# A change to a kernel

A Trainium2 kernel in raw Bass. Each change is traced through the code before it is run; then its result is given, and at the end why.

## The inputs

The reference program's inputs, by name, type and shape:

~~~text
L0_attn_x: float32 [4, 512, 128]
L0_attn_WQ: float32 [128, 128]
L0_attn_WK: float32 [128, 128]
L0_attn_WV: float32 [128, 128]
L0_attn_WO: float32 [128, 128]
L0_ffn_Wr: float32 [128, 8]
L0_ffn_W1: float32 [8, 128, 512]
L0_ffn_b1: float32 [8, 512]
L0_ffn_W2: float32 [8, 512, 128]
L0_ffn_b2: float32 [8, 128]
L1_attn_ln1_g: float32 [128]
L1_attn_ln1_b: float32 [128]
L1_attn_Wq: float32 [128, 1024]
L1_attn_bq: float32 [1024]
L1_attn_Wk: float32 [128, 1024]
L1_attn_bk: float32 [1024]
L1_attn_Wv: float32 [128, 1024]
L1_attn_bv: float32 [1024]
L1_attn_Wg: float32 [128, 1024]
L1_attn_bg: float32 [1024]
L1_attn_decay_logit: float32 [16]
L1_attn_Wo: float32 [1024, 128]
L1_attn_bo: float32 [128]
L1_attn_ln2_g: float32 [128]
L1_attn_ln2_b: float32 [128]
L1_attn_W1: float32 [128, 512]
L1_attn_b1: float32 [512]
L1_attn_W2: float32 [512, 128]
L1_attn_b2: float32 [128]
L1_ffn_w1_w: float32 [512, 128]
L1_ffn_w1_s: float32 [512]
L1_ffn_w2_w: float32 [512, 128]
L1_ffn_w2_s: float32 [512]
L1_ffn_h1_w: float32 [512, 512]
L1_ffn_h1_s: float32 [512]
L1_ffn_h2_w: float32 [512, 512]
L1_ffn_h2_s: float32 [512]
L1_ffn_w3_w: float32 [128, 512]
L1_ffn_w3_s: float32 [128]
~~~

## The kernel

This version passes the check below. Parts that the changes do not touch are left out, as marked.

~~~python
from contextlib import ExitStack
import concourse.bass as bass
from concourse import mybir
ALU = mybir.AluOpType
ACT = mybir.ActivationFunctionType
AXX = mybir.AxisListType.X
F32 = mybir.dt.float32
F32R = mybir.dt.float32r
BF16 = mybir.dt.bfloat16
U32 = mybir.dt.uint32
P = 128
NB = 4
TB = 4
SEQ = TB * P
NT = NB * TB
H = 16
DK = P // H
NG = 4
E = 8
TOPK = 2
CAP = int(NB * SEQ * 1.25 / E)
SLOTS = TOPK * CAP
ST = SLOTS // P
HALF = SLOTS // 2
FF = 4
LF = 8
EPS = 1e-5
DUMP = E * SLOTS
NEG = -1e30
NM = 2 * NG
MXU = (0, 1, 3, 5)
# ... lines 32 to 37 stand in the diff
_at = 0
for _name, _n in COLS:
    COL[_name] = _at
    _at += _n
# ... lines 42 to 47 stand in the diff
        def sb(name, shape, dt=F32):
            return ctx.enter_context(nc.sbuf_tensor(name, shape, dt))
        def sem(name):
            return ctx.enter_context(nc.semaphore(name))
        ps = ctx.enter_context(nc.psum_tensor("ps", [P, 8, 512], F32))
        X = sb("X", [P, NT, P])
        const = sb("const", [P, N_CONST])
        cols = sb("cols", [P, N_COLS])
        rows = sb("rows", [P, len(ROWS), P])
        ident = const[:, 0:P]
# ... lines 58 to 69 left out
        decay = sb("decay", [P, LF])
# ... lines 71 to 76 left out
        xnT = sb("xnT", [P, NB * SEQ])
        V = sb("V", [P, TB * H, 32])
        rq = sb("rq", [P, SEQ], F32R)
        rk = sb("rk", [P, SEQ], F32R)
        QS = sb("QS", [P, 2, SEQ], F32R)
        KS = sb("KS", [P, 2, SEQ], F32R)
        QM = sb("QM", [P, 2, SEQ], F32R)
# ... lines 84 to 87 left out
        O = sb("O", [P, TB, P])
        VR = sb("VR", [P, NT, P])
        OG = sb("OG", [P, SEQ])
        OT = sb("OT", [P, SEQ])
# ... lines 92 to 95 left out
        xn = sb("xn", [P, TB, P])
        wr = sb("wr", [P, E])
        xn2T = sb("xn2T", [P, SEQ])
# ... lines 99 to 116 left out
        wts = sb("wts", [P, 2 * NT])
        zero = sb("zero", [P, 10 * P])
        W1 = sb("W1", [P, 2, FF * P])
        W2 = sb("W2", [P, 2, FF, P])
        XS = sb("XS", [P, 2, ST, P])
        XST = sb("XST", [P, 2, SLOTS])
        HT = sb("HT", [P, 2, FF, SLOTS])
        YS = zero[:, :].rearrange("p (s j n) -> p s j n", s=2, n=P)
        G = HT[:, :, :, :].rearrange("p s f n -> p (s f n)")[:, 0:2 * NT * P].rearrange("p (n c) -> p n c", c=P)
        lw = {n: sb("lw_" + n, [P, LF * P]) for n in ("Wq", "Wk", "Wv", "Wg")}
        lwo = sb("lwo", [P, LF, P])
        lw1 = sb("lw1", [P, FF * P])
        lw2 = sb("lw2", [P, FF, P])
        fw1 = sb("fw1", [P, FF * P])
        fw2 = sb("fw2", [P, FF * P])
        fh1 = sb("fh1", [P, FF, FF * P])
        fh2 = sb("fh2", [P, FF, FF * P])
        fw3 = sb("fw3", [P, FF, P])
        u = VR[:, 0 * TB:1 * TB, :]
        ubo = VR[:, 1 * TB:2 * TB, :]
        r = VR[:, 2 * TB:3 * TB, :]
        rx = VR[:, 3 * TB:4 * TB, :]
        aT = sb("aT", [P, SEQ])
        vs = xnT[:, 0:0 + 2 * SEQ].rearrange("p (a n) -> p a n", a=2)
        gs = xnT[:, 2 * SEQ:2 * SEQ + 2 * SEQ].rearrange("p (a n) -> p a n", a=2)
        Vflat = V[:, :, :].rearrange("p n k -> p (n k)")
# ... lines 143 to 148 stand in the diff
        yo = sb("yo", [P, TB, P])
        xs_dram = nc.dram_tensor("xs_dram", [DUMP + TOPK * NB * SEQ, P], F32, kind="Internal").ap()
        ys_dram = nc.dram_tensor("ys_dram", [DUMP, P], F32, kind="Internal").ap()
        x_in = [sem(f"x_in{b}") for b in range(NB)]
        par_in = sem("par_in")
        w0_in = sem("w0_in")
# ... lines 155 to 177 left out
        ys_out = [sem(f"ys_out{s}") for s in range(2)]
        gathered, rows_here = sem("gathered"), sem("rows_here")
        lC = sem("lC")
        v_paced, g_paced = sem("v_paced"), sem("g_paced")
        varC, rsC, lnC = sem("varC"), sem("rsC"), sem("lnC")
        t_full, t_done = sem("t_full"), sem("t_done")
# ... lines 184 to 191 stand in the diff
        bank = [ps[:, i, :] for i in range(8)]
        tp_bank = bank[7]
        def tiles(ap):
            return ap.rearrange("p (t n) -> p t n", n=P)
        block = ctx.enter_context(nc.Block())
        @block.sync
        def _(sp):
            x_v = d["x"].rearrange("(b t p) n -> b p t n", t=TB, p=P)
            for b in range(NB):
                sp.dma_start(X[:, b * TB:(b + 1) * TB, :], x_v[b]).then_inc(x_in[b], 16)
                if b == 0:
                    sp.dma_start(const[:, :], d["const"]).then_inc(par_in, 16)
                    sp.dma_start(cols[:, :], d["cols"]).then_inc(par_in, 16)
                    for t, n in ((wq, "WQ"), (wk, "WK"), (wv, "WV"), (wo, "WO"), (wr, "Wr")):
                        sp.dma_start(t[:, :], d[n]).then_inc(w0_in, 16)
            for i, n in enumerate(("bo", "b2", "w3_s")):
                sp.dma_start(rows[:, i, :], d[n].partition_broadcast(P)).then_inc(w1_in, 16)
            for e in range(E):
                sp.dma_start(rows[:, 3 + e, :], d["eb2"][e].partition_broadcast(P)).then_inc(w1_in, 16)
# ... lines 211 to 214 left out
            for n in ("Wq", "Wk", "Wv", "Wg"):
                sp.dma_start(lw[n][:, :], d[n]).then_inc(w1_in, 16)
            sp.dma_start(lwo[:, :, :], d["Wo"].rearrange("(f p) n -> p f n", p=P)).then_inc(w1_in, 16)
            for t, n in ((lw1, "W1"), (fw1, "w1_w"), (fw2, "w2_w")):
                sp.dma_start(t[:, :], d[n]).then_inc(w1_in, 16)
            for t, n in ((lw2, "W2"), (fh1, "h1_w"), (fh2, "h2_w"), (fw3, "w3_w")):
                sp.dma_start(t[:, :, :], d[n].rearrange("(f p) n -> p f n", p=P)).then_inc(w1_in, 16)
            with sp.Fori(0, E // 2) as it:
                for s in range(2):
                    x = it * 2 + s
                    sp.wait_ge(y_full, x + 1)
                    sp.dma_start(W1[:, s, :], d["eW1"][bass.ts(x, P), :]).then_inc(ew_in[s], 16)
                    sp.dma_start(W2[:, s, :, :], d["eW2"][bass.ts(x, FF * P), :]
# ... lines 228 to 232 left out
            with sp.Fori(0, NB) as b:
                sp.wait_ge(y_out, b + 1)
                sp.dma_start(d["out"][bass.ts(b, SEQ), :].rearrange("(t p) n -> p t n", p=P),
                             yo[:, :, :]).then_inc(out_done, 16)
            sp.wait_ge(out_done, 16 * NB)
        @block.gpsimd
        def _(g):
# ... lines 240 to 253 left out
            def rsqrt(seen_sem, done_sem, value):
                g.wait_ge(seen_sem, value)
                g.tensor_tensor(rstd[:, :], veps[:, :], mhalf[:, :], ALU.pow).then_inc(done_sem, 1)
            for b in range(NB):
                rsqrt(var0, rs0, b + 1)
            g.wait_ge(zeroed, 64)
            with g.Fori(0, NB) as b:
                rsqrt(varA, rsA, b + 1)
                g.wait_ge(pos_done, b + 1)
                g.sem_inc(g_paced, 1)
                for t in range(TB):
                    for k in range(TOPK):
                        g.indirect_dma_start(
                            out=xs_dram, out_offset=bass.IndirectOffsetOnAxis(ap=posS[:, 2 * t + k:2 * t + k + 1], axis=0),
                            in_=xn[:, t, :], in_offset=None).then_inc(scattered, 16)
            g.wait_ge(ys_out[0], 16 * E // 2)
            g.wait_ge(ys_out[1], 16 * E // 2)
            def gather(b):
                for i in range(2 * TB):
                    c = b * 2 * TB + i
                    g.indirect_dma_start(
                        out=G[:, c, :], out_offset=None, in_=ys_dram,
                        in_offset=bass.IndirectOffsetOnAxis(ap=posG[:, c:c + 1], axis=0)).then_inc(gathered, 16)
# ... lines 277 to 299 stand in the diff
            act.activation(identb[:, :], const[:, 0:P], ACT.Copy).then_inc(bfc, 1)
            act.activation(maskb[:, :], const[:, P:2 * P], ACT.Copy).then_inc(bfc, 1)
            act.activation(maskTb[:, :], const[:, 2 * P:3 * P], ACT.Copy).then_inc(bfc, 1)
            act.activation(trib[:, :], tri_f, ACT.Copy).then_inc(bfc, 1)
            act.activation(decay[:, :], cols[:, COL["decay_logit"]:COL["decay_logit"] + LF], ACT.Sigmoid).then_inc(bfc, 1)
            act.wait_ge(setup, 14)
            for b in range(NB):
                act.wait_ge(tp0, b + 1)
                act.activation(xnT[:, b * SEQ:(b + 1) * SEQ], bank[b % 2], ACT.Copy).then_inc(tc0, 1)
                act.wait_ge(vp0, b + 1)
                act.activation(VR[:, b * TB:(b + 1) * TB, :], tiles(bank[2 + b % 2]), ACT.Copy).then_inc(vc0, 1)
            def round_parts(b, g):
                slot = (g * RSU) % 2
                act.wait_ge(rs_full, b * NG * RSU + g * RSU + 1)
                act.activation(rq[:, :], ps[:, 2 * slot, :], ACT.Identity).then_inc(parts, 1)
                act.activation(rk[:, :], ps[:, 2 * slot + 1, :], ACT.Identity, bias=k_one).then_inc(parts, 1)
# ... lines 316 to 318 left out
            def store_sums(b, g):
                act.wait_ge(pv_done, b * 2 * NG + 2 * g + 4)
                act.activation(OG[:, :], bank[6], ACT.Identity).then_inc(og_done, 1)
            def attention(b, tail, following):
                act.activation(V[:, :, 0:DK], VR[:, bass.ts(b, TB), :].rearrange("p t (h k) -> p (t h) k", k=DK),
                               ACT.Identity).then_inc(v_ready, 1)
                for g in range(NG):
                    if g < NG - 1:
                        round_parts(b, g + 1)
                    elif following:
                        round_parts(b + 1, 0)
                    for i in range(4):
# ... lines 331 to 333 left out
                        for j in range(TB):
                            n = hh * TB + j
                            act.wait_ge(ts_full, b * H * TB + n + 1)
                            act.activation(PT[:, i, j, j * P:SEQ], ps[:, 4 + n % 2, 0:SEQ - j * P], ACT.Exp,
                                           scale=float(DK) ** -0.5).then_inc(exp_done, 1)
# ... lines 339 to 343 left out
            act.wait_ge(vc0, NB)
            round_parts(0, 0)
            attention(0, False, True)
            with act.Fori(1, NB - 1) as b:
                attention(b, True, True)
            attention(NB - 1, True, False)
            gate_exp(NB - 1)
            with act.Fori(0, E // 2) as it:
                for s in range(2):
                    x = it * 2 + s
                    for f in range(FF):
                        act.wait_ge(h_full, x * FF + f + 1)
                        act.activation(HT[:, s, f, :].rearrange("p (a n) -> p a n", a=2),
                                       ps[:, 2 * (f % 2):2 * (f % 2) + 2, 0:HALF], ACT.Gelu,
                                       bias=cols[:, bass.ds(x * FF + (COL["eb1"] + f), 1)]).then_inc(h_done, 1)
                    act.wait_ge(y_done, x + 2)
                    act.dma_start(ys_dram[bass.ts(x, SLOTS), :].rearrange("(j p) n -> p j n", p=P),
# ... lines 361 to 398 stand in the diff
            v.sem_inc(y_full, 2)
            v.sem_inc(xt_full, 2)
            class Order:
                def __init__(self, s, n, it):
                    self.s, self.n, self.it, self.k = s, n, it, 0
                def __call__(self, ins):
                    self.k += 1
                    ins.then_inc(self.s, 1)
                    v.wait_ge(self.s, self.it * self.n + self.k)
            def ln_stats(src, link, var_s):
                v.sem_inc(v_paced, 1)
                for t in range(TB):
                    ins = v.bn_stats(stats[:, t, :], src(t))
                link(ins)
                v.sem_inc(v_paced, 1)
                for t in range(TB):
                    ins = v.bn_aggr(mv[:, t, :], stats[:, t, :])
                link(ins)
                v.tensor_scalar(veps[:, :], mv[:, :, 1], EPS, None, ALU.add).then_inc(var_s, 1)
            def ln_apply(src, dst, rs_s, value, done):
                v.wait_ge(rs_s, value)
                for t in range(TB):
                    ins = v.tensor_scalar(dst(t), src(t), mv[:, t, 0:1], rstd[:, t:t + 1], ALU.subtract, ALU.mult)
                ins.then_inc(done, 1)
            def layernorm(src, dst, link, var_s, rs_s, value, done):
                ln_stats(src, link, var_s)
                ln_apply(src, dst, rs_s, value, done)
            o0 = Order(l0, 0, 0)
            for b in range(NB):
# ... lines 428 to 430 left out
                layernorm(lambda t: X[:, b * TB + t, :], lambda t: xn[:, t, :], o0, var0, rs0, b + 1, xn0)
# ... lines 432 to 434 left out
            v.wait_ge(l0, 2 * NB + 1)
            NLA = 2 * NG
            NLT = 22
            def make_parts(b, g):
# ... lines 439 to 443 left out
                v.scalar_tensor_tensor(out=KS[:, g % 2, :], in0=rk[:, :].bitcast(F32), scalar=k_part,
                                       in1=ps[:, 2 * slot + 1, :], op0=ALU.mult, op1=ALU.add).then_inc(rs_free, 1)
# ... lines 446 to 458 left out
            def add_max(b, g):
                v.wait_ge(m_full, b * NM + MXU[g] + 1)
                v.tensor_tensor(QM[:, g % 2, :], QS[:, g % 2, :].bitcast(F32), tp_bank, ALU.add).then_inc(m_done, 1)
            def attention(b, tail, following):
                link = Order(lA, NLA, b)
                def normalise(g):
# ... lines 465 to 468 left out
                    for t in range(TB):
                        ins = v.tensor_tensor(
                            O[:, t, g * 32:(g + 1) * 32].rearrange("p (i k) -> p i k", k=DK), o[:, t, :, 0:DK],
                            rd[:, t, :].rearrange("p (i a) -> p i a", a=1).to_broadcast([P, 4, DK]), ALU.mult)
                    ins.then_inc(m_done, 1)
# ... lines 474 to 489 left out
            def tail_of(b):
# ... lines 491 to 493 left out
                def piece(name):
                    parts_of[name]()
                def turn():
                    v.wait_ge(e_full, b * 5 + 1)
                    v.tensor_copy(OT[:, :], tp_bank).then_inc(e_done, 1)
                def stats_():
                    v.wait_ge(e_full, b * 5 + 2)
                    xb = X[:, bass.ts(b, TB), :]
                    v.tensor_tensor(xb, tiles(tp_bank), xb, ALU.add).then_inc(e_done, 1)
# ... lines 503 to 507 left out
                def turn2():
                    v.wait_ge(e_full, b * 5 + 3)
                    v.tensor_copy(xn2T[:, :], tp_bank).then_inc(e_done, 1)
                def choose():
# ... lines 512 to 514 left out
                    v.sem_inc(v_paced, 1)
                    for t in range(TB):
                        ins = v.max(top[:, t, :], lg[:, t, :])
                    link(ins)
                    v.sem_inc(v_paced, 1)
                    for t in range(TB):
                        ins = v.max_index(topi[:, t, :], top[:, t, :], lg[:, t, :])
# ... lines 522 to 534 left out
                def place():
# ... lines 536 to 541 left out
                    link(v.tensor_tensor(rv, rv, slot_base.rearrange("p (a n) -> p a n", a=1).to_broadcast([P, TB, 16]), ALU.add))
                    link(v.tensor_tensor(rank[:, :, :], rank[:, :, :], oh[:, :, :], ALU.mult))
                    link(v.tensor_reduce(pos[:, :], rank[:, :, :], AXX, ALU.add))
                    db = dump_row[:, bass.ts(b, 2 * TB)]
                    v.tensor_tensor(posG[:, bass.ts(b, 2 * TB)], pos[:, :], keep[:, :], ALU.mult)
                    link(v.tensor_tensor(pos2[:, :], pos[:, :], db, ALU.subtract))
                    link(v.tensor_tensor(pos2[:, :], pos2[:, :], keep[:, :], ALU.mult))
                    v.tensor_tensor(posS[:, :], pos2[:, :], db, ALU.add).then_inc(pos_done, 1)
                    v.wait_ge(ex_done, b + 1)
                    link(v.tensor_scalar(w1t[:, :], ex[:, :], 1.0, None, ALU.add))
                    link(v.reciprocal(w1t[:, :], w1t[:, :]))
                    wb = wts[:, bass.ts(b, 2 * TB)].rearrange("p (t k) -> p t k", k=2)
                    kb = keep[:, :].rearrange("p (t k) -> p t k", k=2)
                    v.tensor_tensor(wb[:, :, 0], w1t[:, :], kb[:, :, 0], ALU.mult)
                    link(v.tensor_tensor(w1t[:, :], w1t[:, :], ex[:, :], ALU.mult))
                    v.tensor_tensor(wb[:, :, 1], w1t[:, :], kb[:, :, 1], ALU.mult).then_inc(e_done, 1)
                    assert link.k == NLT, link.k
                parts_of = {"turn": turn, "stats": stats_, "norm": norm, "turn2": turn2, "choose": choose, "place": place}
                return piece
# ... lines 561 to 564 left out
            with v.Fori(1, NB - 1) as b:
                attention(b, tail_of(b - 1), True)
            attention(NB - 1, tail_of(NB - 2), False)
            last = tail_of(NB - 1)
# ... lines 569 to 571 left out
            with v.Fori(0, E // 2) as it:
                for s in range(2):
                    x = it * 2 + s
                    v.wait_ge(xt_full, x + 3)
                    v.tensor_copy(XST[:, s, 0:512], bank[6])
                    v.tensor_copy(XST[:, s, 512:SLOTS], bank[7][:, 0:P]).then_inc(xt_done, 1)
                    v.wait_ge(y_full, x + 3)
                    v.wait_ge(ys_out[s], it * 16)
# ... lines 580 to 640 stand in the diff
            pe.wait_ge(w0_in, 80)
            for b in range(NB):
                pe.wait_ge(xn0, b + 1)
                if b >= 2:
                    pe.wait_ge(tc0, b - 1)
                for t in range(TB):
                    mm = pe.transpose(bank[b % 2][:, t * P:(t + 1) * P], xn[:, t, :], ident)
                mm.then_inc(tp0, 1)
# ... lines 649 to 651 left out
                for t in range(TB):
                    c = (b * TB + t) * P
                    mm = pe.matmul(bank[2 + b % 2][:, t * P:(t + 1) * P], xnT[:, c:c + P], wv[:, :], start=True, stop=True)
                mm.then_inc(vp0, 1)
            pe.wait_ge(setup, 14)
            pe.wait_ge(bfc, 4)
            pe.wait_ge(vc0, NB)
            def tail_of(b):
                def piece(name):
                    if name == "turn":
                        for t in range(TB):
                            mm = pe.transpose(tp_bank[:, t * P:(t + 1) * P], O[:, t, :], ident)
                    elif name == "wo":
                        pe.wait_ge(e_done, b * 5 + 1)
                        for t in range(TB):
                            mm = pe.matmul(tp_bank[:, t * P:(t + 1) * P], OT[:, t * P:(t + 1) * P], wo[:, :],
                                           start=True, stop=True)
                    elif name == "turn2":
                        pe.wait_ge(xnA, b + 1)
                        for t in range(TB):
                            mm = pe.transpose(tp_bank[:, t * P:(t + 1) * P], xn[:, t, :], ident)
                    elif name == "logits":
                        pe.wait_ge(e_done, b * 5 + 3)
                        for t in range(TB):
                            mm = pe.matmul(tp_bank[:, t * E:(t + 1) * E], xn2T[:, t * P:(t + 1) * P], wr[:, :],
                                           start=True, stop=True)
                    else:
                        pe.wait_ge(oh_done, b + 1)
                        pe.wait_ge(e_done, b * 5 + 4)
                        for t in range(TB):
                            c = slice(t * 16, (t + 1) * 16)
                            pe.matmul(tp_bank[:, c], trib[:, :], ohb[:, 2 * t:2 * t + 2, :].rearrange("p k e -> p (k e)"),
                                      start=True, stop=False)
                            mm = pe.matmul(tp_bank[:, c], onesb[:, :], seenb[:, t, :], start=False, stop=True)
                    mm.then_inc(e_full, 1)
# ... lines 687 to 697 left out
            def row_scores(b, g, n):
# ... lines 699 to 702 left out
                for a in range(2):
# ... lines 704 to 706 left out
                    mm = pe.matmul(ps[:, 2 * s + a, t * P:(t + 1) * P], identb[:, :], maskb[:, :],
                                   start=False, stop=True)
                mm.then_inc(rs_full, 1)
            def attention(b, tail, following):
# ... lines 711 to 714 left out
                def turn_max(g):
# ... lines 716 to 720 left out
                    mm.then_inc(m_full, 1)
# ... lines 722 to 729 left out
                def values(g, p, js):
# ... lines 731 to 735 left out
                    for j in js:
                        for i in (2 * p, 2 * p + 1):
                            mm = pe.matmul(bank[6][32 * i:32 * i + 32, j * P:SEQ], V[:, j * H + g * 4 + i, :],
                                           PT[:, i, j, j * P:SEQ], start=(j == 0), stop=(j == TB - 1),
                                           skip_group_check=True)
                    if TB - 1 in js:
                        mm.then_inc(pv_done, 1)
                def turn_out(g):
                    claim(OU[g], (3, 5, 5, 5)[g])
                    pe.wait_ge(og_done, b * NG + g + 1)
                    for t in range(TB):
                        mm = pe.transpose(tp_bank[:, t * P:(t + 1) * P], OG[:, t * P:(t + 1) * P], ident)
                    mm.then_inc(m_full, 1)
                def piece(m, e, name):
                    if tail:
                        claim(m, e)
                        tail(name)
# ... lines 753 to 779 left out
            with pe.Fori(1, NB - 1) as b:
                attention(b, tail_of(b - 1), True)
            attention(NB - 1, tail_of(NB - 2), False)
            last = tail_of(NB - 1)
            pe.wait_ge(m_done, NB * NM)
            for name in ("turn", "wo", "turn2", "logits", "ranks"):
                last(name)
            pe.wait_ge(m_done, NB * NM)
            pe.wait_ge(e_done, NB * 5)
            with pe.Fori(0, E // 2) as it:
                for s in range(2):
# ... lines 791 to 793 left out
                    for j in range(ST):
                        mm = pe.transpose(bank[6 + j // 4][:, (j % 4) * P:(j % 4 + 1) * P], XS[:, s, j, :], ident)
                    mm.then_inc(xt_full, 1)
                    pe.wait_ge(xt_done, x + 2)
                    pe.wait_ge(ew_in[s], it * 32 + 32)
                    for f in range(FF):
                        pe.wait_ge(h_done, x * FF + f + 1)
                        for a in range(2):
                            mm = pe.matmul(ps[:, 2 * (f % 2) + a, 0:HALF], W1[:, s, f * P:(f + 1) * P],
                                           XST[:, s, a * HALF:(a + 1) * HALF], start=True, stop=True)
                        mm.then_inc(h_full, 1)
                    pe.wait_ge(h_done, x * FF + FF + 2)
                    pe.wait_ge(y_done, x + 1)
                    for j in range(ST):
                        for f in range(FF):
                            mm = pe.matmul(bank[4 + j // 4][:, (j % 4) * P:(j % 4 + 1) * P], HT[:, s, f, j * P:(j + 1) * P],
                                           W2[:, s, f, :], start=(f == 0), stop=(f == FF - 1))
# ... lines 811 to 863 stand in the diff
    later = i[None, :] > i[:, None]
    c = np.zeros((P, N_CONST), np.float32)
    c[:, 0:P] = np.eye(P)
    c[:, P:2 * P] = np.where(later, NEG, 0.0)
    c[:, 2 * P:3 * P] = np.where(later.T, NEG, 0.0)
# ... lines 869 to 885 left out
def kernel(**inputs):
# ... lines 887 to 890 left out
    col = lambda x: x.reshape(-1, P).T
    dec = np.repeat(a["L1_attn_decay_logit"], LF * P // H)
# ... lines 893 to 895 left out
    arrays = {
        "x": a["L0_attn_x"].reshape(NT * P, P),
        "const": shape_constants(),
        "cols": np.concatenate([col(p) for p in parts], axis=1),
# ... lines 900 to 914 left out
~~~

## The check

Each version is built for the chip and then run in the instruction-level simulator with its race detector on. The run must end, and the outputs must be finite and agree with the reference within bounds. A version can fail by a data race, a semaphore race, a deadlock, NaN or inf, wrong values, a read of memory that it has not written, or a refusal by the build. The simulator fills memory that was never written with NaN and refuses most reads of bytes that still belong to an earlier tile. The race detector takes semaphore waits and drains, with what follows from them, as order. Queue order serves between TensorE's matmuls and transposes, except in the row-tile case below; on another engine it does not order a compute instruction's write after an earlier compute instruction's read, whatever the distance. It also counts as data races, when nothing orders them, two engines on one PSUM bank and 32-partition quadrant, reads included; two matmuls from different row tiles of one tiling mode into one bank and quadrant; and two Pool instructions in which different Q7 cores both read or both write the same 16 partitions, the cores being counted from each operand's start partition. A wait on an engine's compute instruction covers its earlier compute instructions. Most reads of SBUF or PSUM bytes last written under another tensor's name are refused, padding included.

## Change 1, to the kernel above

~~~diff
--- before.py
+++ after.py
@@ -32,6 +32,7 @@
 OU = (2, 4, 6, 7)
 RSU = 1 + 2 * TB
 N_CONST = 4 * P + 16 + 2 * NT + 8 + 3
+TURN2_AT = 5
 COLS = [("ln1_g", 1), ("ln1_b", 1), ("ln2_g", 1), ("ln2_b", 1), ("bq", LF), ("bk", LF), ("bv", LF), ("bg", LF),
         ("decay_logit", LF), ("b1", FF), ("w1_s", FF), ("w2_s", FF), ("h1_s", FF), ("h2_s", FF), ("eb1", E * FF)]
 COL = {}
@@ -42,6 +43,10 @@
 N_COLS = _at
 ROWS = ["bo", "b2", "w3_s"] + [f"eb2_{e}" for e in range(E)]
 ROW = {n: i for i, n in enumerate(ROWS)}
+def TURN(b):
+    return b * 3 + 3 if isinstance(b, int) and b == NB - 1 else b * 3 + 4
+def VAR(b):
+    return b * 4 + 4 if isinstance(b, int) and b == NB - 1 else b * 4 + 6
 def build(nc, d):
     ctx = ExitStack()
     with ctx:
@@ -143,6 +148,9 @@
         kv = OG[:, :]
         st = Vflat[:, 0:0 + 2 * SEQ].rearrange("p (a n) -> p a n", a=2)
         qg = Vflat[:, 2 * SEQ:2 * SEQ + 2 * SEQ].rearrange("p (a n) -> p a n", a=2)
+        xp = O[:, :, :]
+        aT2 = xn2T[:, :]
+        sl = XST[:, :, 0:SEQ]
         oT = PT[:, 0:2, :, :].rearrange("p i j n -> p (i j) n")
         hA = PT[:, 2, :, :]
         hB = PT[:, 3, :, :]
@@ -184,8 +192,9 @@
         qkvg = sem("qkvg")
         v_done, k_done, g_done, q_done = sem("v_done"), sem("k_done"), sem("g_done"), sem("q_done")
         o_ready = sem("o_ready")
-        row_full = sem("row_full")
-        add_in, add_done = sem("add_in"), sem("add_done")
+        lP, lE = sem("lP"), sem("lE")
+        row_full, row_done = sem("row_full"), sem("row_done")
+        u_in, ubo_done, rx_in, rx_done = sem("u_in"), sem("ubo_done"), sem("rx_in"), sem("rx_done")
         hid_full, hid_done = sem("hid_full"), sem("hid_done")
         a_full, sl_done, a_done = sem("a_full"), sem("sl_done"), sem("a_done")
         y_out, out_done = sem("y_out"), sem("out_done")
@@ -277,23 +286,43 @@
             def gather_end(b):
                 g.wait_ge(gathered, 16 * 2 * TB * (b + 1))
                 g.sem_inc(rows_here, 1)
+            def add_bo(c):
+                g.wait_ge(u_in, c + 1)
+                g.tensor_tensor(ubo[:, :, :], u[:, :, :],
+                                rows[:, ROW["bo"]:ROW["bo"] + 1, :].to_broadcast([P, TB, P]), ALU.add).then_inc(ubo_done, 1)
+            def add_b2(c):
+                g.wait_ge(rx_in, c + 1)
+                g.tensor_tensor(rx[:, :, :], rx[:, :, :],
+                                rows[:, ROW["b2"]:ROW["b2"] + 1, :].to_broadcast([P, TB, P]), ALU.add).then_inc(rx_done, 1)
             gather(0)
             gather_end(0)
-            for b in range(NB):
-                rsqrt(varC, rsC, b * 4 + 1)
-                rsqrt(varC, rsC, b * 4 + 2)
-                g.wait_ge(add_in, b * 2 + 1)
-                g.tensor_tensor(ubo[:, :, :], u[:, :, :],
-                                rows[:, ROW["bo"]:ROW["bo"] + 1, :].to_broadcast([P, TB, P]), ALU.add).then_inc(add_done, 1)
-                if b < NB - 1:
-                    gather(b + 1)
-                rsqrt(varC, rsC, b * 4 + 3)
-                g.wait_ge(add_in, b * 2 + 2)
-                g.tensor_tensor(rx[:, :, :], u[:, :, :],
-                                rows[:, ROW["b2"]:ROW["b2"] + 1, :].to_broadcast([P, TB, P]), ALU.add).then_inc(add_done, 1)
-                if b < NB - 1:
-                    gather_end(b + 1)
-                rsqrt(varC, rsC, b * 4 + 4)
+            rsqrt(varC, rsC, 1)
+            rsqrt(varC, rsC, 2)
+            add_bo(0)
+            gather(1)
+            gather_end(1)
+            rsqrt(varC, rsC, 3)
+            rsqrt(varC, rsC, 4)
+            gather(2)
+            gather(3)
+            rsqrt(varC, rsC, 5)
+            add_b2(0)
+            add_bo(1)
+            gather_end(2)
+            gather_end(3)
+            def layer1(b, attn, prep):
+                rsqrt(varC, rsC, VAR(b))
+                if attn:
+                    rsqrt(varC, rsC, VAR(b) + 1)
+                    add_b2(b + 1)
+                if prep:
+                    rsqrt(varC, rsC, VAR(b) + 2)
+                    rsqrt(varC, rsC, VAR(b) + 3)
+                    add_bo(b + 2)
+            with g.Fori(0, NB - 2) as b:
+                layer1(b, True, True)
+            layer1(NB - 2, True, False)
+            layer1(NB - 1, False, False)
         @block.scalar
         def _(act):
             act.wait_ge(par_in, 32)
@@ -361,38 +390,64 @@
                                   YS[:, s, :, :]).then_inc(ys_out[s], 16)
             def col(name, f=0):
                 return cols[:, COL[name] + f:COL[name] + f + 1]
-            with act.Fori(0, NB) as b:
-                act.wait_ge(t_full, b * 3 + 1)
-                act.activation(aT[:, :], bank[4], ACT.Identity, scale=col("ln1_g"), bias=col("ln1_b")).then_inc(t_done, 1)
-                for f in range(LF):
-                    if f >= 2:
-                        act.wait_ge(k_done, b * LF + f - 1)
-                        act.wait_ge(q_done, b * LF + f - 1)
-                    act.wait_ge(qkvg, b * 4 * LF + 4 * f + 1)
-                    act.activation(vs[:, f % 2, :], bank[0], ACT.Identity, bias=col("bv", f)).then_inc(v_done, 1)
-                    act.wait_ge(qkvg, b * 4 * LF + 4 * f + 3)
-                    act.activation(gs[:, f % 2, :], bank[2], ACT.Sigmoid, bias=col("bg", f)).then_inc(g_done, 1)
-                act.wait_ge(t_full, b * 3 + 2)
-                act.activation(aT[:, :], bank[4], ACT.Identity, scale=col("ln2_g"), bias=col("ln2_b")).then_inc(t_done, 1)
+            def turned(n, dst, **kw):
+                act.wait_ge(t_full, n)
+                act.activation(dst, bank[4], ACT.Identity, **kw).then_inc(t_done, 1)
+            def attn_in(n):
+                turned(n, aT[:, :], scale=col("ln1_g"), bias=col("ln1_b"))
+            def ffn_in(n):
+                turned(n, aT2, scale=col("ln2_g"), bias=col("ln2_b"))
+            def vg(c, f):
+                if f >= 2:
+                    act.wait_ge(k_done, c * LF + f - 1)
+                    act.wait_ge(q_done, c * LF + f - 1)
+                act.wait_ge(qkvg, c * 4 * LF + 4 * f + 1)
+                act.activation(vs[:, f % 2, :], bank[0], ACT.Identity, bias=col("bv", f)).then_inc(v_done, 1)
+                act.wait_ge(qkvg, c * 4 * LF + 4 * f + 3)
+                act.activation(gs[:, f % 2, :], bank[2], ACT.Sigmoid, bias=col("bg", f)).then_inc(g_done, 1)
+            def layer1(b, attn, prep):
+                def hidden(n, dst, **kw):
+                    act.wait_ge(hid_full, b * 12 + n + 1)
+                    act.activation(dst, bank[6 + n % 2], ACT.Gelu, **kw).then_inc(hid_done, 1)
+                if attn:
+                    vg(b + 1, 0)
                 for f in range(FF):
-                    act.wait_ge(hid_full, b * 12 + f + 1)
-                    act.activation(hA[:, f, :], bank[6 + f % 2], ACT.Gelu, bias=col("b1", f)).then_inc(hid_done, 1)
-                act.wait_ge(t_full, b * 3 + 3)
-                act.activation(aT[:, :], bank[4], ACT.Identity).then_inc(t_done, 1)
+                    hidden(f, hA[:, f, :], bias=col("b1", f))
+                if attn:
+                    for f in range(1, TURN2_AT):
+                        vg(b + 1, f)
+                turned(TURN(b), aT2)
+                if attn:
+                    for f in range(TURN2_AT, LF):
+                        vg(b + 1, f)
                 for f in range(FF):
                     act.wait_ge(a_full, b * 2 * FF + 2 * f + 1)
                     if f >= 2:
                         act.wait_ge(a_done, b * FF + f - 1)
-                    act.activation(vs[:, f % 2, :], bank[f % 2], ACT.Silu, scale=col("w1_s", f)).then_inc(sl_done, 1)
-                for m, (dst, name) in enumerate(((hB, "h1_s"), (hA, "h2_s"))):
-                    for f in range(FF):
-                        act.wait_ge(hid_full, b * 12 + 4 + 4 * m + f + 1)
-                        act.activation(dst[:, f, :], bank[6 + f % 2], ACT.Gelu, scale=col(name, f)).then_inc(hid_done, 1)
+                    act.activation(sl[:, f % 2, :], bank[f % 2], ACT.Silu, scale=col("w1_s", f)).then_inc(sl_done, 1)
+                for f in range(FF):
+                    hidden(4 + f, hB[:, f, :], scale=col("h1_s", f))
+                if attn:
+                    ffn_in(TURN(b) + 1)
+                for f in range(FF):
+                    hidden(8 + f, hA[:, f, :], scale=col("h2_s", f))
+                if prep:
+                    attn_in(TURN(b) + 2)
+            attn_in(1)
+            for f in range(LF):
+                vg(0, f)
+            attn_in(2)
+            ffn_in(3)
+            with act.Fori(0, NB - 2) as b:
+                layer1(b, True, True)
+            layer1(NB - 2, True, False)
+            layer1(NB - 1, False, False)
         @block.vector
         def _(v):
             v.sem_inc(rs_free, 2)
             v.sem_inc(exp_done, 2)
             v.sem_inc(pv_done, 2)
+            v.sem_inc(hid_done, 1)
             v.sem_inc(xt_done, 1)
             v.sem_inc(h_done, 2)
             v.sem_inc(y_done, 1)
@@ -580,61 +635,111 @@
                     b2 = rows[:, bass.ds(x + ROW["eb2_0"], 1), :]
                     v.tensor_tensor(YS[:, s, 0:4, :], tiles(bank[4]), b2.to_broadcast([P, 4, P]), ALU.add)
                     v.tensor_tensor(YS[:, s, 4:5, :], tiles(bank[5][:, 0:P]), b2, ALU.add).then_inc(y_done, 1)
-            NLC = 8 + 4 + LF + 7
-            with v.Fori(0, NB) as b:
-                link = Order(lC, NLC, b)
-                v.wait_ge(rows_here, b + 1)
-                for k in range(2):
-                    for t in range(TB):
-                        xt = X[:, bass.ds(b * TB + t, 1), :].rearrange("p a n -> p (a n)")
-                        gt = G[:, bass.ds(b * 2 * TB + (2 * t + k), 1), :].rearrange("p a n -> p (a n)")
-                        wt = wts[:, bass.ds(b * 2 * TB + (2 * t + k), 1)]
-                        link(v.scalar_tensor_tensor(out=xt, in0=gt, scalar=wt, in1=xt, op0=ALU.mult, op1=ALU.add))
+            def prepare(c, ln, link):
+                def tile_x(t):
+                    return X[:, bass.ds(c * TB + t, 1), :].rearrange("p a n -> p (a n)")
+                def combine():
+                    v.wait_ge(rows_here, c + 1)
+                    for k in range(2):
+                        for t in range(TB):
+                            xt = tile_x(t)
+                            gt = G[:, bass.ds(c * 2 * TB + (2 * t + k), 1), :].rearrange("p a n -> p (a n)")
+                            wt = wts[:, bass.ds(c * 2 * TB + (2 * t + k), 1)]
+                            ins = v.scalar_tensor_tensor(out=xt, in0=gt, scalar=wt, in1=xt, op0=ALU.mult, op1=ALU.add)
+                        link(ins)
+                def stats1():
+                    ln_stats(tile_x, link, varC)
+                def apply1(first=isinstance(c, int) and c == 0):
+                    if not first:
+                        v.wait_ge(ubo_done, c)
+                    ln_apply(tile_x, lambda t: u[:, t, :], rsC, ln + 1, u_in)
+                def stats2():
+                    v.wait_ge(u_in, c + 1)
+                    ln_stats(lambda t: u[:, t, :], link, varC)
+                def apply2():
+                    ln_apply(lambda t: u[:, t, :], lambda t: xp[:, t, :], rsC, ln + 2, lnC)
+                return [combine, stats1, apply1, stats2, apply2]
+            def attend(c, f, link):
+                fb = f % 2
+                v.wait_ge(qkvg, c * 4 * LF + 4 * f + 2)
+                v.wait_ge(v_done, c * LF + f + 1)
+                v.scalar_tensor_tensor(out=kv[:, :], in0=bank[1], scalar=cols[:, COL["bk"] + f:COL["bk"] + f + 1],
+                                       in1=vs[:, fb, :], op0=ALU.add, op1=ALU.mult).then_inc(k_done, 1)
+                v.wait_ge(k_done, c * LF + f + 1)
+                link(v.tensor_tensor_scan(st[:, fb, :], decay[:, f:f + 1].to_broadcast([P, SEQ]), kv[:, :], 0.0,
+                                          ALU.mult, ALU.add))
+                v.wait_ge(qkvg, c * 4 * LF + 4 * f + 4)
+                v.wait_ge(g_done, c * LF + f + 1)
+                v.scalar_tensor_tensor(out=qg[:, fb, :], in0=bank[3], scalar=cols[:, COL["bq"] + f:COL["bq"] + f + 1],
+                                       in1=gs[:, fb, :], op0=ALU.add, op1=ALU.mult).then_inc(q_done, 1)
+                v.wait_ge(q_done, c * LF + f + 1)
+                v.scalar_tensor_tensor(out=oT[:, f, :], in0=qg[:, fb, :], scalar=0.125, in1=st[:, fb, :],
+                                       op0=ALU.mult, op1=ALU.mult).then_inc(o_ready, 1)
+            def residual(c, row, ln, link):
+                v.wait_ge(row_full, row)
+                v.wait_ge(ubo_done, c + 1)
+                v.tensor_tensor(r[:, :, :], tiles(bank[5]), ubo[:, :, :], ALU.add).then_inc(row_done, 1)
+                v.wait_ge(row_done, row)
+                ln_stats(lambda t: r[:, t, :], link, varC)
+                v.tensor_tensor(rx[:, :, :], r[:, :, :], X[:, bass.ts(c, TB), :], ALU.add).then_inc(rx_in, 1)
+                ln_apply(lambda t: r[:, t, :], lambda t: xn[:, t, :], rsC, ln + 1, lnC)
+            def layer1(b, attn, prep, link):
+                xb = X[:, bass.ts(b, TB), :]
                 def tile_x(t):
                     return X[:, bass.ds(b * TB + t, 1), :].rearrange("p a n -> p (a n)")
-                layernorm(tile_x, lambda t: u[:, t, :], link, varC, rsC, b * 4 + 1, add_in)
-                v.wait_ge(add_in, b * 2 + 1)
-                layernorm(lambda t: u[:, t, :], lambda t: xn[:, t, :], link, varC, rsC, b * 4 + 2, lnC)
-                for f in range(LF):
-                    fb = f % 2
-                    c = COL["decay_logit"]
-                    v.wait_ge(qkvg, b * 4 * LF + 4 * f + 2)
-                    v.wait_ge(v_done, b * LF + f + 1)
-                    v.scalar_tensor_tensor(out=kv[:, :], in0=bank[1], scalar=cols[:, COL["bk"] + f:COL["bk"] + f + 1],
-                                           in1=vs[:, fb, :], op0=ALU.add, op1=ALU.mult).then_inc(k_done, 1)
-                    v.wait_ge(k_done, b * LF + f + 1)
-                    link(v.tensor_tensor_scan(st[:, fb, :], decay[:, f:f + 1].to_broadcast([P, SEQ]), kv[:, :], 0.0,
-                                              ALU.mult, ALU.add))
-                    v.wait_ge(qkvg, b * 4 * LF + 4 * f + 4)
-                    v.wait_ge(g_done, b * LF + f + 1)
-                    v.scalar_tensor_tensor(out=qg[:, fb, :], in0=bank[3], scalar=cols[:, COL["bq"] + f:COL["bq"] + f + 1],
-                                           in1=gs[:, fb, :], op0=ALU.add, op1=ALU.mult).then_inc(q_done, 1)
-                    v.wait_ge(q_done, b * LF + f + 1)
-                    v.scalar_tensor_tensor(out=oT[:, f, :], in0=qg[:, fb, :], scalar=0.125, in1=st[:, fb, :],
-                                           op0=ALU.mult, op1=ALU.mult).then_inc(o_ready, 1)
-                v.wait_ge(row_full, b * 3 + 1)
-                v.wait_ge(add_done, b * 2 + 1)
-                link(v.tensor_tensor(r[:, :, :], tiles(bank[5]), ubo[:, :, :], ALU.add))
-                layernorm(lambda t: r[:, t, :], lambda t: xn[:, t, :], link, varC, rsC, b * 4 + 3, lnC)
-                xb = X[:, bass.ts(b, TB), :]
-                v.tensor_tensor(u[:, :, :], r[:, :, :], xb, ALU.add).then_inc(add_in, 1)
-                v.wait_ge(row_full, b * 3 + 2)
-                v.wait_ge(lnC, b * 3 + 2)
-                v.wait_ge(add_done, b * 2 + 2)
-                link(v.tensor_tensor(r[:, :, :], tiles(bank[5]), rx[:, :, :], ALU.add))
-                layernorm(lambda t: r[:, t, :], lambda t: xn[:, t, :], link, varC, rsC, b * 4 + 4, lnC)
+                def second():
+                    v.wait_ge(row_full, b * 3 + 2)
+                    v.wait_ge(rx_done, b + 1)
+                    v.tensor_tensor(xb, tiles(bank[5]), rx[:, :, :], ALU.add).then_inc(row_done, 1)
+                    v.wait_ge(row_done, b * 3 + 2)
+                    ln_stats(tile_x, link, varC)
+                def second_apply():
+                    ln_apply(tile_x, lambda t: xn[:, t, :], rsC, VAR(b), lnC)
+                if attn:
+                    attend(b + 1, 0, link)
+                    attend(b + 1, 1, link)
+                second()
+                if attn:
+                    attend(b + 1, 2, link)
+                second_apply()
+                if attn:
+                    for f in range(3, LF):
+                        attend(b + 1, f, link)
                 for f in range(FF):
                     v.wait_ge(a_full, b * 2 * FF + 2 * f + 2)
                     v.wait_ge(sl_done, b * FF + f + 1)
                     v.scalar_tensor_tensor(out=hA[:, f, :], in0=bank[2 + f % 2],
                                            scalar=cols[:, COL["w2_s"] + f:COL["w2_s"] + f + 1],
-                                           in1=vs[:, f % 2, :], op0=ALU.mult, op1=ALU.mult).then_inc(a_done, 1)
-                v.wait_ge(row_full, b * 3 + 3)
+                                           in1=sl[:, f % 2, :], op0=ALU.mult, op1=ALU.mult).then_inc(a_done, 1)
+                if attn:
+                    residual(b + 1, b * 3 + 3, VAR(b), link)
+                if prep:
+                    for piece in prepare(b + 2, VAR(b) + 1, link):
+                        piece()
+                v.wait_ge(row_full, b * 3 + (4 if attn else 3))
                 v.wait_ge(out_done, b * 16)
-                link(v.tensor_tensor(yo[:, :, :], tiles(bank[5]),
-                                     rows[:, ROW["w3_s"]:ROW["w3_s"] + 1, :].to_broadcast([P, TB, P]), ALU.mult))
-                v.tensor_tensor(yo[:, :, :], yo[:, :, :], r[:, :, :], ALU.add).then_inc(y_out, 1)
+                v.tensor_tensor(yo[:, :, :], tiles(bank[5]),
+                                rows[:, ROW["w3_s"]:ROW["w3_s"] + 1, :].to_broadcast([P, TB, P]),
+                                ALU.mult).then_inc(row_done, 1)
+                v.wait_ge(row_done, b * 3 + (4 if attn else 3))
+                v.tensor_tensor(yo[:, :, :], yo[:, :, :], xb, ALU.add).then_inc(y_out, 1)
+            link = Order(lP, 0, 0)
+            for piece in prepare(0, 0, link):
+                piece()
+            pieces = prepare(1, 2, link)
+            for f in range(LF):
+                attend(0, f, link)
+                if f >= 2 and pieces:
+                    pieces.pop(0)()
+            residual(0, 1, 4, link)
+            NLC = LF + 2 + 2 + 2 + 4
+            with v.Fori(0, NB - 2) as b:
+                link = Order(lC, NLC, b)
+                layer1(b, True, True, link)
                 assert link.k == NLC, link.k
+            link = Order(lE, 0, 0)
+            layer1(NB - 2, True, False, link)
+            layer1(NB - 1, False, False, link)
         @block.tensor
         def _(pe):
             pe.wait_ge(par_in, 32)
@@ -811,53 +916,83 @@
                     mm.then_inc(y_full, 1)
             pe.wait_ge(w1_in, 16 * 23)
             pe.wait_ge(y_done, E + 1)
-            with pe.Fori(0, NB) as b:
-                def turn(k):
-                    pe.wait_ge(lnC, b * 3 + k + 1)
-                    for t in range(TB):
-                        mm = pe.transpose(bank[4][:, t * P:(t + 1) * P], xn[:, t, :], ident)
-                    mm.then_inc(t_full, 1)
-                    pe.wait_ge(t_done, b * 3 + k + 1)
-                def to_rows(src, w, n):
-                    for t in range(TB):
-                        for f in range(n):
-                            mm = pe.matmul(bank[5][:, t * P:(t + 1) * P], src[:, f, t * P:(t + 1) * P], w[:, f, :],
-                                           start=(f == 0), stop=(f == n - 1))
-                    mm.then_inc(row_full, 1)
-                turn(0)
-                for f in range(LF):
-                    for m, (n, done) in enumerate((("Wv", v_done), ("Wk", k_done), ("Wg", g_done), ("Wq", q_done))):
-                        pe.wait_ge(done, b * LF + f)
-                        pe.matmul(bank[m], lw[n][:, f * P:(f + 1) * P], aT[:, :], start=True, stop=True).then_inc(qkvg, 1)
-                pe.wait_ge(o_ready, b * LF + LF)
-                to_rows(oT, lwo, LF)
-                turn(1)
+            def turn(n, src):
+                pe.wait_ge(lnC, n)
+                pe.wait_ge(t_done, n - 1)
+                for t in range(TB):
+                    mm = pe.transpose(bank[4][:, t * P:(t + 1) * P], src[:, t, :], ident)
+                mm.then_inc(t_full, 1)
+            def to_rows(row, src, w, n):
+                pe.wait_ge(row_done, row - 1)
+                for t in range(TB):
+                    for f in range(n):
+                        mm = pe.matmul(bank[5][:, t * P:(t + 1) * P], src[:, f, t * P:(t + 1) * P], w[:, f, :],
+                                       start=(f == 0), stop=(f == n - 1))
+                mm.then_inc(row_full, 1)
+            def project1(c, f):
+                for m, (n, done) in enumerate((("Wv", v_done), ("Wk", k_done), ("Wg", g_done), ("Wq", q_done))):
+                    pe.wait_ge(done, c * LF + f)
+                    pe.matmul(bank[m], lw[n][:, f * P:(f + 1) * P], aT[:, :], start=True, stop=True).then_inc(qkvg, 1)
+            def layer1(b, attn, prep):
+                def hidden(n, products):
+                    pe.wait_ge(hid_done, b * 12 + n)
+                    for i, (w, x) in enumerate(products):
+                        mm = pe.matmul(bank[6 + n % 2], w, x, start=(i == 0), stop=(i == len(products) - 1))
+                    mm.then_inc(hid_full, 1)
+                if attn:
+                    pe.wait_ge(t_done, TURN(b) - 1)
+                    project1(b + 1, 0)
                 for f in range(FF):
-                    if f >= 2:
-                        pe.wait_ge(hid_done, b * 12 + f - 1)
-                    pe.matmul(bank[6 + f % 2], lw1[:, f * P:(f + 1) * P], aT[:, :], start=True, stop=True).then_inc(hid_full, 1)
-                pe.wait_ge(hid_done, b * 12 + 4)
-                to_rows(hA, lw2, FF)
-                turn(2)
+                    hidden(f, [(lw1[:, f * P:(f + 1) * P], aT2)])
+                if attn:
+                    project1(b + 1, 1)
+                pe.wait_ge(hid_done, b * 12 + 5)
+                to_rows(b * 3 + 2, hA, lw2, FF)
+                if attn:
+                    for f in range(2, TURN2_AT):
+                        project1(b + 1, f)
+                turn(TURN(b), xn)
+                if attn:
+                    for f in range(TURN2_AT, LF):
+                        project1(b + 1, f)
+                pe.wait_ge(t_done, TURN(b))
                 for f in range(FF):
                     if f >= 2:
                         pe.wait_ge(sl_done, b * FF + f - 1)
                         pe.wait_ge(a_done, b * FF + f - 1)
-                    pe.matmul(bank[f % 2], fw1[:, f * P:(f + 1) * P], aT[:, :], start=True, stop=True).then_inc(a_full, 1)
-                    pe.matmul(bank[2 + f % 2], fw2[:, f * P:(f + 1) * P], aT[:, :], start=True, stop=True).then_inc(a_full, 1)
+                    elif attn:
+                        pe.wait_ge((v_done, k_done)[f], (b + 2) * LF)
+                        pe.wait_ge((g_done, q_done)[f], (b + 2) * LF)
+                    pe.matmul(bank[f % 2], fw1[:, f * P:(f + 1) * P], aT2, start=True, stop=True).then_inc(a_full, 1)
+                    pe.matmul(bank[2 + f % 2], fw2[:, f * P:(f + 1) * P], aT2, start=True, stop=True).then_inc(a_full, 1)
+                if attn:
+                    pe.wait_ge(o_ready, (b + 2) * LF)
+                    to_rows(b * 3 + 3, oT, lwo, LF)
                 pe.wait_ge(a_done, b * FF + FF)
-                for m, (src, w) in enumerate(((hA, fh1), (hB, fh2))):
-                    if m:
-                        pe.wait_ge(hid_done, b * 12 + 8)
-                    for f in range(FF):
-                        n = 4 + 4 * m + f
-                        pe.wait_ge(hid_done, b * 12 + n - 1)
-                        for c in range(FF):
-                            mm = pe.matmul(bank[6 + f % 2], w[:, c, f * P:(f + 1) * P], src[:, c, :],
-                                           start=(c == 0), stop=(c == FF - 1))
-                        mm.then_inc(hid_full, 1)
-                pe.wait_ge(hid_done, b * 12 + 12)
-                to_rows(hA, fw3, FF)
+                for f in range(FF):
+                    hidden(4 + f, [(fh1[:, c, f * P:(f + 1) * P], hA[:, c, :]) for c in range(FF)])
+                if attn:
+                    turn(TURN(b) + 1, xn)
+                pe.wait_ge(hid_done, b * 12 + 9)
+                for f in range(FF):
+                    hidden(8 + f, [(fh2[:, c, f * P:(f + 1) * P], hB[:, c, :]) for c in range(FF)])
+                if prep:
+                    turn(TURN(b) + 2, xp)
+                pe.wait_ge(hid_done, b * 12 + 13)
+                to_rows(b * 3 + (4 if attn else 3), hA, fw3, FF)
+            turn(1, xp)
+            pe.wait_ge(t_done, 1)
+            for f in range(LF):
+                project1(0, f)
+            turn(2, xp)
+            pe.wait_ge(o_ready, LF)
+            to_rows(1, oT, lwo, LF)
+            turn(3, xn)
+            pe.wait_ge(t_done, 3)
+            with pe.Fori(0, NB - 2) as b:
+                layer1(b, True, True)
+            layer1(NB - 2, True, False)
+            layer1(NB - 1, False, False)
 def shape_constants():
     import numpy as np
     i = np.arange(P)
~~~

### Trace

1. Hunks, in order.
- Constants: `TURN2_AT`, then `TURN(b)` and `VAR(b)`, which number the turns and rsqrts.
- Views: `xp` on O, `aT2` on xn2T, `sl` on XST.
- Semaphores: `add_in`/`add_done` go; `lP, lE, row_done, u_in, ubo_done, rx_in, rx_done` come.
- Pool: gathers, `add_bo` and `add_b2` reordered; `gathered`, `rows_here`, `varC`, `rsC`.
- ACT: `turned`, `vg`, `hidden` interleaved; banks 0-4, 6, 7.
- Vector: `hid_done` seeded with 1; `prepare`, `attend`, `residual`, `layer1`; buffers u, ubo, r, rx, xn, xp, X, yo; banks 1-3 and 5.
- PE: the matching order over banks 0-7.

2. Turn numbers. PE prologue does turns 1, 2, 3. `TURN(b)` gives 4 at b=0, 7 at b=1, 10 at b=2, and the special case 3*3+3 = 12 at b=3. With +1 and +2 the sequence is 4,5,6; 7,8,9; 10,11; 12. Vector increments `lnC` in `apply2(0)`, `apply2(1)`, `residual(0)`, then per layer in `second_apply`, `residual`, `apply2`: the same 1 to 12. ACT's order is attn_in 1, attn_in 2, ffn_in 3, then turned, ffn_in, attn_in. All three agree.

3. Rsqrt numbers. Prologue: 1,2 for block 0, 3,4 for block 1, 5 for `residual(0)`. `VAR`: 6, 10, 14, and 16 at b=3. Layer 0 uses 6 (second), 7 (residual), 8 and 9 (prepare); layer 1 uses 10-13; layer 2 uses 14, 15; layer 3 uses 16. The Pool order matches. Each `ln_stats` is followed by its `ln_apply` before the next, so veps, mv and rstd are never overwritten unread; the `link` waits cover vector's earlier reads of mv and stats.

4. Link counts. Layer with attn and prep: 8 attends, 2 in `second`, 2 in `residual`, 2 in combine, 2 in stats1, 2 in stats2 = 18. `NLC` = 8+2+2+2+4 = 18, so the assert holds. `lP` and `lE` run straight, with n=0.

5. Bank 5. Rows: 1; 2,3,4; 5,6,7; 8,9,10; 11,12. `to_rows` waits `row_done, row - 1`, and vector increments `row_done` at each read of bank 5. At b=3 the numbers are b*3+2 = 11 and b*3+3 = 12. No overlap.

6. Banks 6 and 7. Vector's seed makes `hid_done` equal 1+12b+k+1 after product k. `hidden(n)` waits 12b+n, which is product n-2 evacuated. The consumers wait 12b+5, +9 and +13, being 4, 8 and 12 products. The seed is long before, since PE has waited on later vector work such as `y_done`.

7. Does layer 3 read aT2 before ffn_in 11 has written it? There is no `t_done` wait in front of its hidden(0). In layer 2, PE waits `hid_done` 2*12+13; the ACT instruction behind that increment follows ffn_in(11) in ACT's stream, both are compute instructions, and a wait on an engine's compute instruction covers its earlier compute instructions. Ordered.

8. Banks 0-3 between projections and FFN. For f=0 and 1 under attn, PE waits `(v_done, k_done)[f]` and `(g_done, q_done)[f]` at (b+2)*8, which frees banks 0,2 and then 1,3. Going back, PE has waited `a_done` b*4+4; vector's a_done follows its `sl_done` wait, so ACT's reads of banks 0 and 1 are covered as well. In layer 3 that same wait from layer 2 protects f=0 and 1.

9. Shared buffers. xp: `apply2(1)` overwrites O only after vector has seen `qkvg` of projections that follow turn(1). ubo: could `add_bo(1)` destroy block 0's rows before `residual(0)` reads them? Pool places it behind `rsqrt(varC, rsC, 5)`, and vector's fifth varC follows that read. u: `apply1` waits `ubo_done, c`. rx: vector's `second` reads it before `residual` of the same layer rewrites it. hA: vector writes it after `row_full` b*3+2, so PE has read it. sl: written after a_full, behind PE's last XST reads.

10. Is there a cycle in a layer? PE's project1(b+1,3) needs attend 2, which vector runs after `second()`; row 3b+2 is issued before project 2, and Pool's `add_b2` for block b was issued in the previous stage. Project 4 needs attend 3, behind rsC `VAR(b)`, next on Pool. Turn `TURN(b)` waits the same `second_apply`. ACT has the vg and turned calls in PE's order. In the prologue the five pieces pop at f=2 to 6, so lnC reaches 2 before PE's turn(2) must pass. No cycle.

11. The gathers. The removed loop issued `gather(b + 1)` and reached `gather_end(b + 1)` before the next gather, so at each wait on `gathered` every issued increment was required. Now Pool runs `gather(2)` and `gather(3)` back to back, then rsqrt 5, `add_b2(0)`, `add_bo(1)`, and only then `gather_end(2)`. Each gather has 8 DMAs of 16, so 128. Before this pair `gathered` stands at 256. With both in flight the total is 512, and `gather_end(2)` waits `16 * 2 * TB * (b + 1)` = 384.

12. Does anything force gather(2)'s 128 to be the ones that fill 384? Both sets raise the one semaphore, and the printed lines between issue and wait depend on `varC`, `rx_in` and `u_in`, none of which waits for a gather. The Trainium skill's DMA page says DMAs through the same engine are not ordered by queue and that two DMAs in flight on one semaphore let early completions of the later fill the count of the earlier; it asks for one semaphore per in-flight slot. So increments of block 3's rows can meet the wait for block 2's.

13. Consequence. `rows_here` becomes 3 by that wait; vector's `combine` for c=2 in layer 0 waits `rows_here` 3 and reads G[16..23]. `gather_end(3)` waits 512, which requires everything, but it raises rows_here to 4, later than what combine(2) needs. The wait at 512 does not repair the one at 384. gather_end(1) is clean: at its wait only 256 have been issued.

14. Weighing. Numbering, banks and buffer reuse close. The one fault is the intermediate wait of 384 on `gathered` with 512 issued. It is an ordering fault whatever the timing, met at Pool's wait itself, ahead of the unordered read of G that follows from it. The values would probably still be right, since much work separates issue from read. The expected result is a semaphore race on `gathered`; the residual doubt is whether the detector treats one Pool queue's DMAs as ordered.

Verdict before the run: it fails with a semaphore race (chance of passing: 17 in 100).

### Result

The version failed with a semaphore race.

~~~text
SemaphoreRace: Pool (I-354) waits for semaphore $154 gathered >= 384, which can be met by Pool (I-301) (incremented it to 272), Pool (I-304) (incremented it to 288), Pool (I-307) (incremented it to 304), Pool (I-310) (incremented it to 320), Pool (I-313) (incremented it to 336), Pool (I-316) (incremented it to 352), Pool (I-319) (incremented it to 368), Pool (I-322) (incremented it to 384) and also by Pool (I-325) (incremented it to 400), Pool (I-328) (incremented it to 416), Pool (I-331) (incremented it to 432), Pool (I-334) (incremented it to 448), Pool (I-337) (incremented it to 464), Pool (I-340) (incremented it to 480), Pool (I-343) (incremented it to 496), Pool (I-346) (incremented it to 512): on hardware the wait may pass after either.
~~~

## Trying a fix

Steps 11 to 13 found this. Pool's wait (I-354) is `gather_end(2)`, `gathered` >= 384; I-301 to I-322 are the eight DMAs of `gather(2)`, raising it from 256 to 384, and I-325 to I-346, up to 512, those of `gather(3)`.

~~~diff
--- before.py
+++ after.py
@@ -309,6 +309,6 @@
             add_b2(0)
             add_bo(1)
-            gather_end(2)
             gather_end(3)
+            g.sem_inc(rows_here, 1)
             def layer1(b, attn, prep):
                 rsqrt(varC, rsC, VAR(b))
~~~

With 512 issued, the wait for 512 needs every increment, so none can stand in for another; the wait for 384 is gone. `rows_here` then rises by two increments to 4, and `combine` for blocks 2 and 3 still gets its 3 and 4. Both gathers stay in flight together. No new cycle arises, as the gathers depend on nothing later. The remaining risk is a fault in the reordered layers that this message hid. Chance of passing: 86 in 100.

The patched version passed the check.

The run confirms that waiting for all 512 closes the race on `gathered`, and that no further fault hid behind it in the simulator; the patched version was not run on a chip. It cures the fault and keeps both gathers in flight together. What it gives up is separate signalling: `rows_here` can reach 3, for block 2, only after block 3's rows have landed as well. No other printed place needs mending.

## Why change 1 failed

The rule comes from the message and the Trainium skill's DMA page: a wait on a count is sound only if no increment outside those it counts can fill it. An uncounted increment is harmless when it is ordered after the wait, or after the increments that the wait counts.

In the passing kernel, `gather_end(b + 1)` came before the next `gather`, so every wait needed all issued increments.

A chip could be harmed: `rows_here` could reach 3 and `combine` for block 2 read `G` rows not yet landed; not run.

The trace in hindsight. The forecast before the first run was right, by the true cause. Step 12 decided it, on the counts of step 11.

One phrase in step 12 is false: `varC`, `rx_in` and `u_in`, "none of which waits for a gather". The fifth `varC` comes after `combine` for blocks 0 and 1, which wait for `rows_here` 1 and 2, so gathers 0 and 1 lie behind it. Gathers 2 and 3 do not, and the finding stands. Step 1 also gives ACT banks 0-4, but ACT's changed code reads banks 0, 1, 2, 4, 6 and 7 and never bank 3; nothing rests on it.

The failing result settles step 14's doubt for this wait: the checker does not take the increments that these DMAs of one Pool queue make on `gathered` as ordered. Step 14's "values would probably still be right" was a guess, not run.

To carry over. When a change lets two batches of DMAs share one semaphore before the first batch's wait, compare the wait's value with every increment that may have been made by then; a value below that total does not say which batch landed, unless the later batch's increments are ordered after those of the first.
